# A change to a kernel

A Trainium2 kernel in raw Bass. Each change is traced through the code before it is run; then its result is given, and at the end why.

## The inputs

From the reference program:

~~~python
kernel_name = 'mk_flamingo_gated_d1_seqx_r4_439fe1'
~~~

The reference program's inputs, by name, type and shape:

~~~text
x: float32 [8, 256, 512]
ctx_2048: float32 [8, 256, 512]
g_xattn: float32 [1]
g_ffn: float32 [1]
L0_xattn_Wq: float32 [1024, 512]
L0_xattn_Wk: float32 [512, 128]
L0_xattn_Wv: float32 [512, 128]
L0_xattn_Wsk: float32 [512, 128]
L0_xattn_Wsv: float32 [512, 128]
L0_xattn_Wo: float32 [512, 512]
L0_ffn_w_router: float32 [512, 128]
L0_ffn_w_gate: float32 [512, 2048]
L0_ffn_w_up: float32 [512, 2048]
L0_ffn_w_down: float32 [256, 512]
L0_ffn_amplitudes: float32 [128, 8, 2]
L0_ffn_expert_scale: float32 [128]
L0_ffn_shared_w_gate: float32 [512, 512]
L0_ffn_shared_w_up: float32 [512, 512]
L0_ffn_shared_w_down: float32 [512, 512]
~~~

## The kernel

This version passes the check below. Parts that the changes do not touch are left out, as marked.

~~~python
from contextlib import ExitStack
import numpy as np
import concourse.bass as bass
from concourse import mybir
ALU = mybir.AluOpType
ACT = mybir.ActivationFunctionType
AX = mybir.AxisListType
F32 = mybir.dt.float32
F32R = mybir.dt.float32r
P = 128
B, T, HID = 8, 256, 512
H, HK = 32, 8
G = H // HK
D = HID // H
W = 64
NB = T // W
HC = HID // P
TB = T // P
NT = B * TB
# ... lines 20 to 25 stand in the diff
FS = 512
FFN_EPS = 1e-8
NG = 4
GT = B * T // NG
def wait_alone(eng, sem, value, passed):
    eng.wait_ge(sem, value)
    eng.sem_inc(passed, 1)
def newton_rsqrt(dve, done, count, var_eps, root, rstd, tmp):
    def link(ins):
        count[0] += 1
        ins.then_inc(done, 1)
        dve.wait_ge(done, count[0])
    link(dve.reciprocal(rstd, root))
    link(dve.tensor_tensor(tmp, rstd, rstd, ALU.mult))
    link(dve.tensor_tensor(tmp, tmp, var_eps, ALU.mult))
    link(dve.tensor_scalar(tmp, tmp, -0.5, 1.5, ALU.mult, ALU.add))
    link(dve.tensor_tensor(rstd, rstd, tmp, ALU.mult))
def build_attention(nc, ctx, a, X, ident, x1_stats):
    def sb(name, shape, dt=F32):
        return ctx.enter_context(nc.sbuf_tensor(name, shape, dt))
    def ps(name, shape):
        return ctx.enter_context(nc.psum_tensor(name, shape, F32))
    def sem(name):
        return ctx.enter_context(nc.semaphore(name))
    WQ = {h: sb(f"wq_{h}", [P, 2 * HC, HID], F32R) for h in ("hi", "lo")}
    WKV = {h: sb(f"wkv_{h}", [P, 4, HC, P], F32R) for h in ("hi", "lo")}
    WO = {h: sb(f"wo_{h}", [P, HC, HID], F32R) for h in ("hi", "lo")}
    ctx_rows = sb("ctx_rows", [P, TB, HID])
    xn = sb("xn", [P, TB, HID])
    AT = {h: sb(f"actT_{h}", [P, 2 * HC, T], F32R) for h in ("hi", "lo")}
    Q = {h: sb(f"qT_{h}", [P, 2, NB, 2, W], F32R) for h in ("hi", "lo")}
    K = {h: sb(f"kT_{h}", [P, NB, 2, W], F32R) for h in ("hi", "lo")}
    KM = {h: sb(f"kmask_{h}", [P, 2, NB * 2 * W], F32R) for h in ("hi", "lo")}
    VT = sb("vT", [P, NB, 2, W])
    VA = sb("v_ones", [P, NB, HK, 2 * D])
    bias = sb("bias", [P, HK * 2, 4 * W])
    SC = sb("scores_sb", [P, RING, 2, 4 * W])
    NM = sb("neg_max", [P, RING, 2])
    PT = sb("probsT", [P, 2, 2 * NB, G, W])
    OS = sb("oT_sums", [P, T])
    RI = sb("inv_sums", [P, TB, G])
    O = sb("o_rows", [P, TB, HID])
    OT = {h: sb(f"oT_{h}", [P, TB, HC, P], F32R) for h in ("hi", "lo")}
    stage = PT[:, :, :, :, :].rearrange("p b h r q -> p (b h r q)").rearrange("p (s n) -> p s n", s=4)
    rel_pen = SC[:, 0, :, :]
    head_rows = sb("head_rows", [P, HK])
    slopes = sb("slopes", [P, 2 * HK])
    stats = sb("stats", [P, NT, 6])
    mv = sb("mean_var", [P, NT, 2])
    var_eps = sb("var_eps", [P, NT])
# ... lines 76 to 93 stand in the diff
    v_turned, v_ready, km_ready = sem("v_turned"), sem("v_ready"), sem("km_ready")
    scores_mm, sc_done, exp_done, probs_t = sem("scores_mm"), sem("sc_done"), sem("exp_done"), sem("probs_t")
# ... lines 96 to 103 stand in the diff
    wo_d = a["L0_xattn_Wo"].rearrange("(c p) n -> p c n", p=P)
    kv_d = [a[f"L0_xattn_{n}"].rearrange("(c p) n -> p c n", p=P) for n in ("Wsk", "Wk", "Wsv", "Wv")]
    def q_order(part, c):
        return part[:, c, :].rearrange("p (r g d) -> p g r d", r=G, g=HK)
    halves = []
    for c in range(2 * HC):
        halves.append((wq_d[:, c, :], {h: q_order(WQ[h], c) for h in WQ}, ("g r d", dict(g=HK, r=G))))
    for m in range(4):
        halves.append((kv_d[m], {h: WKV[h][:, m] for h in WKV}, ("c n", dict(c=HC))))
    for c in range(HC):
        halves.append((wo_d[:, c, :], {h: WO[h][:, c, :] for h in WO}, None))
    def raw(n):
        v = stage[:, (n // 2) % 4, (n % 2) * HID:(n % 2 + 1) * HID]
        shape = halves[n][2]
        return v.rearrange(f"p ({shape[0]}) -> p {shape[0]}", **shape[1]) if shape else v
    def probs_out(eng, nce, b, u):
        g, i = divmod(u, NB)
        if i < 2 and g >= 2:
            eng.wait_ge(pv_mm, b * HK + g - 1)
        eng.wait_ge(probs_t, b * UNITS + u + 1)
        first = 1 if i == 0 else 0
        dst = PT[:, g % 2, 2 * i + first:2 * i + 2].rearrange("p h r q -> p (h r q)")
        src = PX[:, u % 2, first:2].rearrange("p h k q -> p (h k q)")
        if u % 2 == 0:
# ... lines 128 to 159 stand in the diff
                    pool.wait_ge(proj_lo, b * 5 + 5)
                if g >= 2:
                    pool.wait_ge(scores_mm, b * UNITS + NB * (g - 1))
                for h in ("hi", "lo"):
# ... lines 164 to 221 stand in the diff
        def link(ins):
# ... lines 223 to 330 stand in the diff
        def turn_probs(b, u):
            g, i = divmod(u, NB)
            pe.wait_ge(exp_done, b * 2 * UNITS + 2 * u + 2)
            if u >= 2:
                pe.wait_ge(pt_done[u % 2], b * UNITS // 2 + u // 2)
            first = 1 if i == 0 else 0
            for h in range(first, 2):
                for pp in range(2):
                    ins = pe.transpose(PX[:, u % 2, h, pp, :], SC[:, u % RING, pp, (h - first) * P:(h - first + 1) * P],
                                       ident[:])
            ins.then_inc(probs_t, 1)
        def times_v(b, g):
            if g == 0:
                pe.wait_ge(v_ready, b + 1)
# ... lines 345 to 351 stand in the diff
                    ins = pe.matmul(PO[32 * r:32 * r + 2 * D, j * W:j * W + n], VA[:, j, g, :],
                                    PT[:, g % 2, 2 * j + 1:2 * j + 1 + n // W, r, :],
                                    start=j == 0, stop=j == NB - 1, skip_group_check=True)
# ... lines 355 to 416 stand in the diff
    def ps(name, shape):
        return ctx.enter_context(nc.psum_tensor(name, shape, F32))
    def sem(name):
        return ctx.enter_context(nc.semaphore(name))
    TOK = B * T
    XT = {h: sb(f"xnT_{h}", [P, HC, TOK], F32R) for h in ("hi", "lo")}
    big = sb("big", [P, 4, TOK])
    hT = big[:, :, :]
    mixed, cB = big[:, 0:2, :], big[:, 2, :]
    WB = {h: sb(f"w_{h}", [P, 2, 2, 4 * P], F32R) for h in ("hi", "lo")}
    raw = sb("w_raw", [P, 2, 2, 4 * P])
    DL = {h: sb(f"down_{h}", [P, 2, 4, P], F32R) for h in ("hi", "lo")}
    PR_ = sb("probs", [P, NT, E + 4])
    left = sb("probs_left", [P, NT * (E + 4)])
    probs_left = left[:, :].rearrange("p (t e) -> p t e", t=NT)
    coeffT = left[:, 0:TOK]
    SG = sb("silu_gate", [P, 2, GT])
    BS = sb("basis", [P, 2, GT])
    xn, logitsT = BS, SG
    MR = sb("mix_column", [P, P])
    amp = sb("amp", [P, KB, 2])
    amp2 = sb("amp2", [P, KB])
    mix = sb("mix", [P, KB])
    escale = sb("escale", [P, 1])
    col = {n: sb(n, [P, 1]) for n in ("mix_sum", "gate_f", "tanh_gate_f")}
    mv = sb("mean_var1", [P, NT, 2])
    ln = {n: sb(n, [P, NT]) for n in ("var_eps1", "root1", "rstd1", "tmp1")}
    top8 = sb("top8", [P, NT, 8])
    per_tile = {n: sb(n, [P, NT]) for n in ("row_max", "row_sum", "row_inv", "top_sum", "top_inv")}
    PT = ps("ps_turn", [P, 2, GT])
    PG = ps("ps_gate", [P, 2, GT])
    PU = ps("ps_up", [P, 2, GT])
    consts_in, chain, root_done, tg_done = sem("f_consts"), sem("f_chain"), sem("f_root"), sem("f_tg")
    ve_done, ready = sem("f_var"), sem("f_ready")
    raw_in = [sem("raw_in0"), sem("raw_in1")]
    w_hi, w_lo = sem("w_hi_done"), sem("w_lo_done")
    xn_ready, xn_t, xT_hi, xT_lo = sem("f_xn"), sem("f_xnT"), sem("f_xT_hi"), sem("f_xT_lo")
    router_mm, logits_out, logits_t, logits_in = sem("router_mm"), sem("logits_out"), sem("logits_t"), sem("logits_in")
    shifted, exp_done, coeff_done, coeff_t, coeff_out = (
        sem("shifted"), sem("f_exp"), sem("coeff_done"), sem("coeff_t"), sem("coeff_out"))
    gate_mm, up_mm, silu_done, prod_done, basis_done, acc_done = (
        sem("gate_mm"), sem("up_mm"), sem("silu_done"), sem("prod_done"), sem("basis_done"), sem("acc_done"))
    mr_ready, cb_mm, cb_out = sem("mr_ready"), sem("cb_mm"), sem("cb_out")
    sd_hi, sd_lo, sd_mm, sd_out = sem("sd_hi"), sem("sd_lo"), sem("sd_mm"), sem("sd_out")
    d_hi, d_lo, d_mm, d_out, stored = sem("d_hi"), sem("d_lo"), sem("d_mm"), sem("d_out"), sem("stored")
# ... lines 462 to 469 left out
    def _(sp):
        for dst, src in ((amp[:], a["L0_ffn_amplitudes"]), (escale[:], a["L0_ffn_expert_scale"].rearrange("(e o) -> e o", o=1)),
                         (col["gate_f"][:], a["g_ffn"].partition_broadcast(P))):
            sp.dma_start(dst, src).then_inc(consts_in, 16)
        def load(idx, slot, first, second):
            if not isinstance(idx, int) or idx >= 2:
                sp.wait_ge(w_lo, (idx - 1) * 2)
            sp.dma_start(raw[:, slot, 0, :].rearrange("p (c n) -> p c n", c=first.shape[1])
                         if first.shape[1] * first.shape[2] == 4 * P else
                         raw[:, slot, 0, 0:2 * P].rearrange("p (c n) -> p c n", c=2), first).then_inc(raw_in[slot], 16)
            sp.dma_start(raw[:, slot, 1, :].rearrange("p (c n) -> p c n", c=second.shape[1])
                         if second.shape[1] * second.shape[2] == 4 * P else
                         raw[:, slot, 0, 2 * P:4 * P].rearrange("p (c n) -> p c n", c=2), second).then_inc(raw_in[slot], 16)
# ... lines 483 to 496 left out
        with sp.Fori(0, NT) as t:
            sp.wait_ge(d_out, t + 1)
            sp.dma_start(out_t[:, bass.ds(t, 1)], X[:, bass.ds(t, 1), :]).then_inc(stored, 16)
        sp.wait_ge(stored, 16 * NT)
# ... lines 501 to 503 left out
    def _(pool):
        pool.memset(PR_[:, :, E:E + 4], -5.0).then_inc(ready, 1)
        def split_lo(idx, slot, width=4 * P):
            pool.wait_ge(w_hi, idx * 2 + 2)
            for half in range(2):
                h, lo = (half, 0) if width == 4 * P else (0, half * width)
                where = (slice(None), slot, h, slice(lo, lo + width))
                pool.tensor_tensor(WB["lo"][where], raw[where], WB["hi"][where].bitcast(F32),
                                   ALU.subtract).then_inc(w_lo, 1)
# ... lines 513 to 515 left out
        pool.wait_ge(sd_hi, NT)
        pool.wait_ge(sd_lo, NT)
        pool.memset(mixed, 0.0).then_inc(ready, 1)
        pool.wait_ge(ready, 2)
        def add_up(e, i):
            for t in range(NG):
                pool.wait_ge(basis_done, e * NG + t + 1)
                dst = mixed[:, i, t * GT:(t + 1) * GT]
                pool.tensor_tensor(dst, dst, BS[:, t % 2, :], ALU.add).then_inc(acc_done, 1)
# ... lines 525 to 529 left out
    def _(act):
        def split_hi(idx, slot, used=None, width=4 * P):
            act.wait_ge(raw_in[slot], (idx - slot) * 16 + 32)
            if used:
                act.wait_ge(*used)
            for half in range(2):
                h, lo = (half, 0) if width == 4 * P else (0, half * width)
                where = (slice(None), slot, h, slice(lo, lo + width))
                act.activation(WB["hi"][where], raw[where], ACT.Copy).then_inc(w_hi, 1)
        act.wait_ge(consts_in, 48)
        act.activation(col["tanh_gate_f"][:], col["gate_f"][:], ACT.Tanh).then_inc(tg_done, 1)
        split_hi(0, 0, width=2 * P)
        split_hi(1, 1)
        act.wait_ge(ve_done, 1)
        act.activation(ln["root1"][:], ln["var_eps1"][:], ACT.Sqrt).then_inc(root_done, 1)
        with act.Fori(0, NT // 2) as p:
            for s in range(2):
                act.wait_ge(xn_t, p * 2 + s + 1)
                act.activation(at_tile(XT["hi"], p * 2 + s), PT[:, s, :].rearrange("p (c n) -> p c n", c=HC),
                               ACT.Copy).then_inc(xT_hi, 1)
# ... lines 550 to 575 left out
            act.activation(DL["hi"][:, s, 0:chunks, :], at_tile(src, t), ACT.Copy).then_inc(done, 1)
# ... lines 577 to 614 left out
    def _(dve):
        count = [0]
        def link(ins):
            count[0] += 1
            ins.then_inc(chain, 1)
            dve.wait_ge(chain, count[0])
# ... lines 621 to 634 left out
        with dve.Fori(0, NT // 2) as p:
            for s in range(2):
                one = bass.ds(p * 2 + s, 1)
# ... lines 638 to 641 left out
                dve.tensor_tensor(at_tile(XT["lo"], p * 2 + s), PT[:, s, :].rearrange("p (c n) -> p c n", c=HC),
                                  at_tile(XT["hi"], p * 2 + s).bitcast(F32), ALU.subtract).then_inc(xT_lo, 1)
# ... lines 644 to 693 left out
            dve.tensor_tensor(DL["lo"][:, s, 0:chunks, :], at_tile(src, t), DL["hi"][:, s, 0:chunks, :].bitcast(F32),
                              ALU.subtract).then_inc(lo, 1)
        def add_rows(mm, done, t, s):
            row = X[:, bass.ds(t, 1), :].rearrange("p o d -> p (o d)")
# ... lines 698 to 736 left out
    def _(pe):
# ... lines 738 to 743 left out
        def proj(out, stat, mov, chunks):
            n = [(c, s, m) for c in range(chunks) for s, m in PASSES]
            for j, (c, s, m) in enumerate(n):
                ins = pe.matmul(out, stat(s, c), mov(m, c), start=j == 0, stop=j == len(n) - 1)
            return ins
# ... lines 749 to 831 left out
def build(nc, a, out):
    with ExitStack() as whole:
        X = whole.enter_context(nc.sbuf_tensor("x_rows", [P, NT, HID], F32))
        ident = whole.enter_context(nc.sbuf_tensor("ident", [P, P], F32))
        x1_stats = whole.enter_context(nc.sbuf_tensor("x1_stats", [P, NT, 6], F32))
# ... lines 837 to 866 left out
~~~

## The check

Each version is built for the chip and then run in the instruction-level simulator with its race detector on. The run must end, and the outputs must be finite and agree with the reference within bounds. A version can fail by a data race, a semaphore race, a deadlock, NaN or inf, wrong values, a read of memory that it has not written, or a refusal by the build. The simulator fills memory that was never written with NaN and refuses most reads of bytes that still belong to an earlier tile.

## Change 1, to the kernel above

~~~diff
--- before.py
+++ after.py
@@ -20,6 +20,7 @@
 UNITS = HK * NB
 RING = 4
 LN_EPS = 1e-5
+BANKS = 3
 MASKED = -3.0e38
 PASSES = (("hi", "hi"), ("lo", "hi"), ("hi", "lo"))
 E, TOPK, KB, FI = 128, 4, 8, 256
@@ -76,18 +77,17 @@
     root = sb("root", [P, NT])
     rstd = sb("rstd", [P, NT])
     tmp = sb("tmp", [P, NT])
-    eps = sb("eps", [P, 1])
     gate = sb("gate", [P, 1])
     tg = sb("tanh_gate", [P, 1])
     PJ = ps("ps_proj", [P, 2, HID])
-    PS = ps("ps_scores", [P, 2, 2, 4 * W])
+    PS = ps("ps_scores", [P, BANKS, 2, 4 * W])
     PX = ps("ps_probsT", [P, 2, 2, 2, P])
-    PO = ps("ps_oT", [P, HID])
-    PN = ps("ps_o", [P, HID])
-    consts_in, weights_in, x_in, ctx_in = sem("consts_in"), sem("weights_in"), sem("x_in"), sem("ctx_in")
+    PON = ps("ps_o", [P, 2, T])
+    PO, PN = PON[:, 0, :], PON[:, 1, :]
+    consts_in, ident_in, x_in, ctx_in = sem("consts_in"), sem("ident_in"), sem("x_in"), sem("ctx_in")
     stage_in = [sem(f"stage_in{s}") for s in range(4)]
-    weights_hi, weights_lo, chain, root_done, tg_done = (
-        sem("weights_hi"), sem("weights_lo"), sem("chain"), sem("root_done"), sem("tg_done"))
+    weights_hi, chain, root_done, tg_done = sem("weights_hi"), sem("chain"), sem("root_done"), sem("tg_done")
+    weights_lo = [sem("weights_lo_pool"), sem("weights_lo_dve")]
     pool_ready, dve_passed = sem("pool_ready"), sem("dve_passed")
     xn_ready, prep_t, prep_hi, prep_lo = sem("xn_ready"), sem("prep_t"), sem("prep_hi"), sem("prep_lo")
     proj_mm, proj_hi, proj_lo = sem("proj_mm"), sem("proj_hi"), sem("proj_lo")
@@ -96,8 +96,8 @@
     pt_done = [sem("pt_done_act"), sem("pt_done_dve")]
     pv_mm, oT_out, o_turned, inv_done, o_done = (
         sem("pv_mm"), sem("oT_out"), sem("o_turned"), sem("inv_done"), sem("o_done"))
-    oT_mm, oT_hi, oT_lo, wo_mm, x1_done, st_done = (
-        sem("oT_mm"), sem("oT_hi"), sem("oT_lo"), sem("wo_mm"), sem("x1_done"), sem("st_done"))
+    oT_mm, oT_hi, oT_lo, wo_mm, x1_done, ve_done = (
+        sem("oT_mm"), sem("oT_hi"), sem("oT_lo"), sem("wo_mm"), sem("x1_done"), sem("ve_done"))
     x_t = a["x"].rearrange("b (t p) d -> p b t d", p=P)
     ctx_t = a["ctx_2048"].rearrange("b (t p) d -> p b t d", p=P)
     wq_d = a["L0_xattn_Wq"].rearrange("(c p) n -> p c n", p=P)
@@ -128,32 +128,49 @@
             nce.activation(dst, src, ACT.Copy).then_inc(pt_done[0], 1)
         else:
             nce.tensor_copy(dst, src).then_inc(pt_done[1], 1)
+    def wait_split(eng, n):
+        eng.wait_ge(weights_lo[n % 2], n // 2 + 1)
+    def split_lo(eng, n):
+        eng.wait_ge(weights_hi, n + 1)
+        eng.tensor_tensor(halves[n][1]["lo"], raw(n), halves[n][1]["hi"].bitcast(F32),
+                          ALU.subtract).then_inc(weights_lo[n % 2], 1)
+    def tile_columns(i):
+        src, t = i // TB, i % TB
+        return slice(None), slice(src * HC, (src + 1) * HC), slice(t * P, (t + 1) * P)
+    def row(view, n):
+        return view[:, bass.ds(n, 1), :].rearrange("p o d -> p (o d)")
+    TURN, OUT = 2, 3
+    PV, PV_OUT, TURN_O, NORM = 7, 8, 9, 10
+    PREP = [6, 10, 14, 18]
     block = ctx.enter_context(nc.Block())
     @block.sync
     def _(sp):
+        sp.dma_start(ctx_rows[:], ctx_t[:, 0]).then_inc(ctx_in, 16)
+        sp.dma_start(ident[:], a["identity"]).then_inc(ident_in, 16)
         sp.dma_start(X[:, 0:TB, :], x_t[:, 0]).then_inc(x_in, 16)
-        sp.dma_start(ctx_rows[:], ctx_t[:, 0]).then_inc(ctx_in, 16)
-        for dst, src in ((ident[:], a["identity"]), (head_rows[:], a["head_rows"]), (slopes[:], a["slopes"]),
-                         (rel_pen, a["rel_pen"]), (gate[:], a["g_xattn"].partition_broadcast(P))):
-            sp.dma_start(dst, src).then_inc(consts_in, 16)
         for n in range(len(halves)):
             if n >= 8:
-                sp.wait_ge(weights_lo, n - 8 + 2 - n % 2)
+                wait_split(sp, n - 8)
             src = halves[n][0]
             dst = stage[:, (n // 2) % 4, (n % 2) * HID:(n % 2 + 1) * HID]
             if len(src.shape) == 3:
                 dst = dst.rearrange("p (c n) -> p c n", c=HC)
             sp.dma_start(dst, src).then_inc(stage_in[(n // 2) % 4], 16)
-            if n < B - 1:
-                sp.dma_start(X[:, TB * (n + 1):TB * (n + 2), :], x_t[:, n + 1]).then_inc(x_in, 16)
+            if n == 7:
+                for dst, src in ((head_rows[:], a["head_rows"]), (slopes[:], a["slopes"]), (rel_pen, a["rel_pen"]),
+                                 (gate[:], a["g_xattn"].partition_broadcast(P))):
+                    sp.dma_start(dst, src).then_inc(consts_in, 16)
+        for n in range(1, B):
+            sp.dma_start(X[:, TB * n:TB * (n + 1), :], x_t[:, n]).then_inc(x_in, 16)
         with sp.Fori(0, B - 1) as b:
             sp.wait_ge(prep_t, b * 4 + 2)
             sp.dma_start(ctx_rows[:], ctx_t[:, bass.ds(b + 1, 1)].rearrange("p b t d -> p (b t) d")).then_inc(ctx_in, 16)
     @block.gpsimd
     def _(pool):
         pool.memset(VA[:], 1.0).then_inc(pool_ready, 1)
-        pool.memset(eps[:], LN_EPS).then_inc(pool_ready, 1)
-        pool.wait_ge(consts_in, 80)
+        for n in range(0, len(halves), 2):
+            split_lo(pool, n)
+        pool.wait_ge(consts_in, 64)
         with pool.Fori(0, B) as b:
             for g in range(HK):
                 if g == 0:
@@ -164,58 +181,103 @@
                     pool.tensor_tensor(KM[h][:, g % 2, :], K[h][:].bitcast(F32).rearrange("p j s w -> p (j s w)"),
                                        head_rows[:, g:g + 1].broadcast_to([P, NB * 2 * W]),
                                        ALU.mult).then_inc(km_ready, 1)
+    def probs_out(eng, nce, b, u):
+        g, i = divmod(u, NB)
+        if i < 2 and g >= 2:
+            eng.wait_ge(pv_mm, b * HK + g - 1)
+        eng.wait_ge(probs_t, b * UNITS + u + 1)
+        first = 1 if i == 0 else 0
+        dst = PT[:, g % 2, 2 * i + first:2 * i + 2].rearrange("p h r q -> p (h r q)")
+        src = PX[:, u % 2, first:2].rearrange("p h k q -> p (h k q)")
+        if u % 2 == 0:
+            nce.activation(dst, src, ACT.Copy).then_inc(pt_done[0], 1)
+        else:
+            nce.tensor_copy(dst, src).then_inc(pt_done[1], 1)
     @block.scalar
     def _(act):
-        act.wait_ge(pool_ready, 2)
-        act.wait_ge(consts_in, 80)
+        def split_hi(n):
+            act.wait_ge(stage_in[(n // 2) % 4], 32 * (n // 8) + 16 * (n % 2) + 16)
+            act.activation(halves[n][1]["hi"], raw(n), ACT.Copy).then_inc(weights_hi, 1)
+        def prep(b, i):
+            act.wait_ge(prep_t, b * 4 + i + 1)
+            act.activation(AT["hi"][tile_columns(i)], PJ[:, i % 2, :].rearrange("p (c n) -> p c n", c=HC),
+                           ACT.Copy).then_inc(prep_hi, 1)
+        def proj_out(b, n):
+            act.wait_ge(proj_mm, b * 6 + n + 1)
+            if n < 4:
+                act.activation(Q["hi"][:, n // 2, :, n % 2, :],
+                               PJ[:, n % 2, 0:T].rearrange("p (i w) -> p i w", i=NB), ACT.Copy).then_inc(proj_hi, 1)
+            else:
+                dst = K["hi"] if n == 4 else VT
+                act.activation(dst[:].rearrange("p j s w -> p s j w"),
+                               PJ[:, n % 2, :].rearrange("p (s j w) -> p s j w", s=2, j=NB),
+                               ACT.Copy).then_inc(proj_hi, 1)
+        def exps(b, s):
+            n = 2 * W if s % NB == 0 else 4 * W
+            for pp in range(2):
+                act.wait_ge(sc_done, b * 2 * UNITS + 2 * s + pp + 1)
+                act.activation(SC[:, s % RING, pp, 0:n], SC[:, s % RING, pp, 0:n], ACT.Exp,
+                               bias=NM[:, s % RING, pp:pp + 1], scale=-1.0).then_inc(exp_done, 1)
+        def pv_out(b, g):
+            act.wait_ge(pv_mm, b * HK + g + 1)
+            if g >= 1:
+                act.wait_ge(o_turned, b * HK + g)
+            act.activation(OS[:], PO, ACT.Copy).then_inc(oT_out, 1)
+        def oT_high(b, t):
+            act.wait_ge(oT_mm, b * TB + t + 1)
+            act.activation(OT["hi"][:, t], PX[:, t].rearrange("p h k n -> p (h k) n"), ACT.Copy).then_inc(oT_hi, 1)
+        def boundary(b, before, after):
+            if before:
+                pv_out(b - 1, HK - 2)
+                probs_out(act, nc.scalar, b - 1, UNITS - 2)
+            if after:
+                proj_out(b, 0)
+                proj_out(b, 1)
+            if before:
+                pv_out(b - 1, HK - 1)
+            if after:
+                proj_out(b, 2)
+                proj_out(b, 3)
+            if before:
+                for t in range(TB):
+                    oT_high(b - 1, t)
+            if after:
+                proj_out(b, 4)
+                proj_out(b, 5)
+        def units(b, last):
+            for s in range(UNITS):
+                exps(b, s)
+                if s >= OUT and (s - OUT) % 2 == 0:
+                    probs_out(act, nc.scalar, b, s - OUT)
+                g, r = divmod(s - PV_OUT, NB)
+                if r == 0 and g >= 0:
+                    pv_out(b, g)
+                if not last and s - 1 in PREP:
+                    prep(b + 1, PREP.index(s - 1))
+        act.wait_ge(ve_done, 1)
+        act.activation(root[:, 0:TB], var_eps[:, 0:TB], ACT.Sqrt).then_inc(root_done, 1)
+        prep(0, 0)
+        prep(0, 1)
+        for n in range(4):
+            split_hi(n)
+        prep(0, 2)
+        prep(0, 3)
+        for n in range(4, 12):
+            split_hi(n)
+        act.wait_ge(ve_done, 2)
+        act.activation(root[:, TB:NT], var_eps[:, TB:NT], ACT.Sqrt).then_inc(root_done, 1)
+        boundary(0, False, True)
+        for n in range(12, len(halves)):
+            split_hi(n)
+        act.wait_ge(consts_in, 64)
         act.activation(tg[:], gate[:], ACT.Tanh).then_inc(tg_done, 1)
-        def split_hi(n):
-            act.wait_ge(stage_in[(n // 2) % 4], 32 * (n // 8) + 32)
-            for_part = halves[n][1]["hi"]
-            act.activation(for_part, raw(n), ACT.Copy).then_inc(weights_hi, 1)
-        for n in range(8):
-            split_hi(n)
-        act.wait_ge(st_done, 1)
-        act.activation(root[:], var_eps[:], ACT.Sqrt).then_inc(root_done, 1)
-        for n in range(8, len(halves)):
-            split_hi(n)
-        with act.Fori(0, B) as b:
-            for i in range(4):
-                act.wait_ge(prep_t, b * 4 + i + 1)
-                src, t = i // 2, i % 2
-                act.activation(AT["hi"][:, src * HC:(src + 1) * HC, t * P:(t + 1) * P],
-                               PJ[:, i % 2, :].rearrange("p (c n) -> p c n", c=HC), ACT.Copy).then_inc(prep_hi, 1)
-            for n in range(6):
-                act.wait_ge(proj_mm, b * 6 + n + 1)
-                if n < 4:
-                    act.activation(Q["hi"][:, n // 2, :, n % 2, :],
-                                   PJ[:, n % 2, 0:T].rearrange("p (i w) -> p i w", i=NB), ACT.Copy).then_inc(proj_hi, 1)
-                else:
-                    dst = K["hi"] if n == 4 else VT
-                    act.activation(dst[:].rearrange("p j s w -> p s j w"),
-                                   PJ[:, n % 2, :].rearrange("p (s j w) -> p s j w", s=2, j=NB),
-                                   ACT.Copy).then_inc(proj_hi, 1)
-            for s in range(UNITS + 12):
-                if s < UNITS:
-                    i = s % NB
-                    n = 2 * W if i == 0 else 4 * W
-                    for pp in range(2):
-                        act.wait_ge(sc_done, b * 2 * UNITS + 2 * s + pp + 1)
-                        act.activation(SC[:, s % RING, pp, 0:n], SC[:, s % RING, pp, 0:n], ACT.Exp,
-                                       bias=NM[:, s % RING, pp:pp + 1], scale=-1.0).then_inc(exp_done, 1)
-                u = s - 3
-                if 0 <= u < UNITS and u % 2 == 0:
-                    probs_out(act, nc.scalar, b, u)
-                g, r = divmod(s - 8, NB)
-                if r == 0 and 0 <= g < HK:
-                    act.wait_ge(pv_mm, b * HK + g + 1)
-                    if g >= 1:
-                        act.wait_ge(o_turned, b * HK + g)
-                    act.activation(OS[:], PO[:, 0:T], ACT.Copy).then_inc(oT_out, 1)
-            for t in range(TB):
-                act.wait_ge(oT_mm, b * TB + t + 1)
-                act.activation(OT["hi"][:, t], PJ[:, t, :].rearrange("p (c n) -> p c n", c=HC),
-                               ACT.Copy).then_inc(oT_hi, 1)
+        units(0, False)
+        with act.Fori(1, B - 1) as b:
+            boundary(b, True, True)
+            units(b, False)
+        boundary(B - 1, True, True)
+        units(B - 1, True)
+        boundary(B, True, False)
     @block.vector
     def _(dve):
         count = [0]
@@ -223,108 +285,191 @@
             count[0] += 1
             ins.then_inc(chain, 1)
             dve.wait_ge(chain, count[0])
-        dve.wait_ge(consts_in, 80)
+        def row_stats(first, last):
+            for t in range(first, last):
+                dve.wait_ge(x_in, 16 * (t // TB + 1))
+                link(dve.bn_stats(stats[:, t, :], X[:, t, :]))
+                ins = dve.bn_aggr(mv[:, t, :], stats[:, t, :])
+            link(ins)
+            ts = slice(first, last)
+            dve.tensor_scalar(var_eps[:, ts], mv[:, ts, 1], LN_EPS, None, ALU.add).then_inc(ve_done, 1)
+        def inverse_roots(first, last):
+            dve.wait_ge(root_done, 1 if first == 0 else 2)
+            ts = slice(first, last)
+            newton_rsqrt(dve, chain, count, var_eps[:, ts], root[:, ts], rstd[:, ts], tmp[:, ts])
+        def normalise(b, t):
+            one = bass.ds(b * TB + t, 1)
+            dve.tensor_scalar(xn[:, t, :], row(X, b * TB + t), mv[:, one, 0], rstd[:, one],
+                              ALU.subtract, ALU.mult).then_inc(xn_ready, 1)
+        def prep(b, i):
+            dve.wait_ge(prep_hi, b * 4 + i + 1)
+            dve.tensor_tensor(AT["lo"][tile_columns(i)], PJ[:, i % 2, :].rearrange("p (c n) -> p c n", c=HC),
+                              AT["hi"][tile_columns(i)].bitcast(F32), ALU.subtract).then_inc(prep_lo, 1)
+        def proj_out(b, n):
+            dve.wait_ge(proj_hi, b * 6 + n + 1)
+            if n < 4:
+                dve.tensor_tensor(Q["lo"][:, n // 2, :, n % 2, :],
+                                  PJ[:, n % 2, 0:T].rearrange("p (i w) -> p i w", i=NB),
+                                  Q["hi"][:, n // 2, :, n % 2, :].bitcast(F32), ALU.subtract).then_inc(proj_lo, 1)
+            else:
+                dve.tensor_tensor(K["lo"][:].rearrange("p j s w -> p s j w"),
+                                  PJ[:, n % 2, :].rearrange("p (s j w) -> p s j w", s=2, j=NB),
+                                  K["hi"][:].bitcast(F32).rearrange("p j s w -> p s j w"),
+                                  ALU.subtract).then_inc(proj_lo, 1)
+        def maxima(b, s):
+            g, i = divmod(s, NB)
+            n = 2 * W if i == 0 else 4 * W
+            if s >= RING:
+                dve.wait_ge(probs_t, b * UNITS + s - RING + 1)
+            wait_alone(dve, scores_mm, b * UNITS + s + 1, dve_passed)
+            for pp in range(2):
+                dve.tensor_tensor_reduce(SC[:, s % RING, pp, 0:n], PS[:, s % BANKS, pp, 0:n],
+                                         bias[:, 2 * g + pp, 4 * W - n:4 * W], -float(D) ** -0.5, 3e38,
+                                         ALU.add, ALU.min, NM[:, s % RING, pp:pp + 1]).then_inc(sc_done, 1)
+        def norm(b, g):
+            dve.wait_ge(o_turned, b * HK + g + 1)
+            v = PN.rearrange("p (t r e) -> p t r e", t=TB, r=G)
+            dve.reciprocal(RI[:], v[:, :, :, D]).then_inc(inv_done, 1)
+            dve.wait_ge(inv_done, b * HK + g + 1)
+            dve.tensor_tensor(O[:, :, g * G * D:(g + 1) * G * D].rearrange("p t (r d) -> p t r d", r=G),
+                              v[:, :, :, 0:D], RI[:].unsqueeze(3).broadcast_to([P, TB, G, D]),
+                              ALU.mult).then_inc(o_done, 1)
+        def oT_low(b, t):
+            dve.wait_ge(oT_hi, b * TB + t + 1)
+            dve.tensor_tensor(OT["lo"][:, t], PX[:, t].rearrange("p h k n -> p (h k) n"),
+                              OT["hi"][:, t].bitcast(F32), ALU.subtract).then_inc(oT_lo, 1)
+        def residual(b, t):
+            x1 = row(X, b * TB + t)
+            dve.wait_ge(wo_mm, b * TB + t + 1)
+            dve.scalar_tensor_tensor(out=x1, in0=PS[:, t].rearrange("p k n -> p (k n)"), scalar=tg[:, 0:1],
+                                     in1=x1, op0=ALU.mult, op1=ALU.add).then_inc(x1_done, 1)
+            dve.wait_ge(x1_done, b * TB + t + 1)
+            dve.bn_stats(row(x1_stats, b * TB + t), x1)
+        def boundary(b, before, after):
+            if before:
+                probs_out(dve, nc.vector, b - 1, UNITS - 3)
+                norm(b - 1, HK - 2)
+                probs_out(dve, nc.vector, b - 1, UNITS - 1)
+            if after:
+                for n in range(3):
+                    proj_out(b, n)
+            if before:
+                norm(b - 1, HK - 1)
+            if after:
+                proj_out(b, 3)
+            if before:
+                for t in range(TB):
+                    oT_low(b - 1, t)
+            if after:
+                proj_out(b, 4)
+            if before:
+                for t in range(TB):
+                    residual(b - 1, t)
+            if after:
+                dve.wait_ge(v_turned, b + 1)
+                dve.tensor_copy(VA[:, :, :, 0:D], PJ[:, 0, :].rearrange("p (j g d) -> p j g d", j=NB, g=HK)
+                                ).then_inc(v_ready, 1)
+        def units(b, last):
+            for s in range(UNITS):
+                maxima(b, s)
+                if s >= OUT and (s - OUT) % 2 == 1:
+                    probs_out(dve, nc.vector, b, s - OUT)
+                g, r = divmod(s - NORM, NB)
+                if r == 0 and g >= 0:
+                    norm(b, g)
+                if not last:
+                    if s < TB:
+                        normalise(b + 1, s)
+                    if s - 2 in PREP:
+                        prep(b + 1, PREP.index(s - 2))
+        row_stats(0, TB)
+        inverse_roots(0, TB)
+        for t in range(TB):
+            normalise(0, t)
+        prep(0, 0)
+        prep(0, 1)
+        split_lo(dve, 1)
+        split_lo(dve, 3)
+        prep(0, 2)
+        prep(0, 3)
+        for n in range(5, 12, 2):
+            split_lo(dve, n)
+        dve.wait_ge(consts_in, 64)
         for k in range(2 * HK):
             ins = dve.scalar_tensor_tensor(out=bias[:, k, :], in0=rel_pen[:, 0, :], scalar=slopes[:, k:k + 1],
                                            in1=rel_pen[:, 1, :], op0=ALU.mult, op1=ALU.add)
         link(ins)
-        def split_lo(n):
-            dve.wait_ge(weights_hi, n + 1)
-            dve.tensor_tensor(halves[n][1]["lo"], raw(n), halves[n][1]["hi"].bitcast(F32),
-                              ALU.subtract).then_inc(weights_lo, 1)
-        for n in range(8):
-            split_lo(n)
-        for t in range(NT):
-            dve.wait_ge(x_in, 16 * (t // TB + 1))
-            link(dve.bn_stats(stats[:, t, :], X[:, t, :]))
-            ins = dve.bn_aggr(mv[:, t, :], stats[:, t, :])
-        link(ins)
-        dve.wait_ge(pool_ready, 2)
-        link(dve.tensor_scalar(var_eps[:], mv[:, :, 1], LN_EPS, None, ALU.add))
-        dve.tensor_copy(tmp[:], var_eps[:]).then_inc(st_done, 1)
-        dve.wait_ge(root_done, 1)
-        newton_rsqrt(dve, chain, count, var_eps[:], root[:], rstd[:], tmp[:])
-        for n in range(8, len(halves)):
-            split_lo(n)
+        row_stats(TB, NT)
+        boundary(0, False, True)
+        inverse_roots(TB, NT)
+        for n in range(13, len(halves), 2):
+            split_lo(dve, n)
+        dve.wait_ge(pool_ready, 1)
         dve.wait_ge(tg_done, 1)
-        with dve.Fori(0, B) as b:
-            for t in range(TB):
-                dve.tensor_scalar(xn[:, t, :], X[:, bass.ds(b * TB + t, 1), :].rearrange("p o d -> p (o d)"),
-                                  mv[:, bass.ds(b * TB + t, 1), 0], rstd[:, bass.ds(b * TB + t, 1)],
-                                  ALU.subtract, ALU.mult).then_inc(xn_ready, 1)
-            for i in range(4):
-                dve.wait_ge(prep_hi, b * 4 + i + 1)
-                src, t = i // 2, i % 2
-                where = (slice(None), slice(src * HC, (src + 1) * HC), slice(t * P, (t + 1) * P))
-                dve.tensor_tensor(AT["lo"][where], PJ[:, i % 2, :].rearrange("p (c n) -> p c n", c=HC),
-                                  AT["hi"][where].bitcast(F32), ALU.subtract).then_inc(prep_lo, 1)
-            for n in range(5):
-                dve.wait_ge(proj_hi, b * 6 + n + 1)
-                if n < 4:
-                    dve.tensor_tensor(Q["lo"][:, n // 2, :, n % 2, :],
-                                      PJ[:, n % 2, 0:T].rearrange("p (i w) -> p i w", i=NB),
-                                      Q["hi"][:, n // 2, :, n % 2, :].bitcast(F32), ALU.subtract).then_inc(proj_lo, 1)
-                else:
-                    dve.tensor_tensor(K["lo"][:].rearrange("p j s w -> p s j w"),
-                                      PJ[:, n % 2, :].rearrange("p (s j w) -> p s j w", s=2, j=NB),
-                                      K["hi"][:].bitcast(F32).rearrange("p j s w -> p s j w"),
-                                      ALU.subtract).then_inc(proj_lo, 1)
-            dve.wait_ge(v_turned, b + 1)
-            dve.tensor_copy(VA[:, :, :, 0:D], PJ[:, 0, :].rearrange("p (j g d) -> p j g d", j=NB, g=HK)
-                            ).then_inc(v_ready, 1)
-            for s in range(UNITS + 12):
-                if s < UNITS:
-                    g, i = divmod(s, NB)
-                    n = 2 * W if i == 0 else 4 * W
-                    if s >= RING:
-                        dve.wait_ge(probs_t, b * UNITS + s - RING + 1)
-                    wait_alone(dve, scores_mm, b * UNITS + s + 1, dve_passed)
-                    for pp in range(2):
-                        dve.tensor_tensor_reduce(SC[:, s % RING, pp, 0:n], PS[:, s % 2, pp, 0:n],
-                                                 bias[:, 2 * g + pp, 4 * W - n:4 * W], -float(D) ** -0.5, 3e38,
-                                                 ALU.add, ALU.min, NM[:, s % RING, pp:pp + 1]).then_inc(sc_done, 1)
-                u = s - 3
-                if 0 <= u < UNITS and u % 2 == 1:
-                    probs_out(dve, nc.vector, b, u)
-                g, r = divmod(s - 10, NB)
-                if r == 0 and 0 <= g < HK:
-                    dve.wait_ge(o_turned, b * HK + g + 1)
-                    v = PN[:, 0:T].rearrange("p (t r e) -> p t r e", t=TB, r=G)
-                    dve.reciprocal(RI[:], v[:, :, :, D]).then_inc(inv_done, 1)
-                    dve.wait_ge(inv_done, b * HK + g + 1)
-                    dve.tensor_tensor(O[:, :, g * G * D:(g + 1) * G * D].rearrange("p t (r d) -> p t r d", r=G),
-                                      v[:, :, :, 0:D], RI[:].unsqueeze(3).broadcast_to([P, TB, G, D]),
-                                      ALU.mult).then_inc(o_done, 1)
-            for t in range(TB):
-                dve.wait_ge(oT_hi, b * TB + t + 1)
-                dve.tensor_tensor(OT["lo"][:, t], PJ[:, t, :].rearrange("p (c n) -> p c n", c=HC),
-                                  OT["hi"][:, t].bitcast(F32), ALU.subtract).then_inc(oT_lo, 1)
-            for t in range(TB):
-                row = X[:, bass.ds(b * TB + t, 1), :].rearrange("p o d -> p (o d)")
-                dve.wait_ge(wo_mm, b * TB + t + 1)
-                dve.scalar_tensor_tensor(out=row, in0=PS[:, t].rearrange("p k n -> p (k n)"), scalar=tg[:, 0:1],
-                                         in1=row, op0=ALU.mult, op1=ALU.add).then_inc(x1_done, 1)
-                dve.wait_ge(x1_done, b * TB + t + 1)
-                dve.bn_stats(x1_stats[:, bass.ds(b * TB + t, 1), :].rearrange("p o d -> p (o d)"), row)
+        units(0, False)
+        with dve.Fori(1, B - 1) as b:
+            boundary(b, True, True)
+            units(b, False)
+        boundary(B - 1, True, True)
+        units(B - 1, True)
+        boundary(B, True, False)
     @block.tensor
     def _(pe):
-        pe.wait_ge(consts_in, 80)
-        pe.wait_ge(weights_lo, len(halves))
-        def proj(out, stat, mov, chunks):
-            n = [(c, s, m) for c in chunks for s, m in PASSES]
-            for j, (c, s, m) in enumerate(n):
-                ins = pe.matmul(out, stat(s, c), mov(m, c), start=j == 0, stop=j == len(n) - 1)
+        def product(out, stat, mov, chunks, before=None):
+            for c in chunks:
+                if before:
+                    before(c)
+                for j, (s, m) in enumerate(PASSES):
+                    ins = pe.matmul(out, stat(s, c), mov(m, c), start=c == chunks[0] and j == 0,
+                                    stop=c == chunks[-1] and j == 2)
             return ins
-        def score(b, s):
+        def prep(b, i):
+            src, t = i // TB, i % TB
+            if src == 0:
+                pe.wait_ge(ctx_in, b * 16 + 16)
+            else:
+                pe.wait_ge(xn_ready, b * TB + t + 1)
+            if i >= 2:
+                pe.wait_ge(prep_lo, b * 4 + i - 1)
+            rows = ctx_rows if src == 0 else xn
+            for c in range(HC):
+                ins = pe.transpose(PJ[:, i % 2, c * P:(c + 1) * P], rows[:, t, c * P:(c + 1) * P], ident[:])
+            ins.then_inc(prep_t, 1)
+        def proj(b, n, first):
+            if n == 0:
+                pe.wait_ge(prep_lo, b * 4 + 4)
+            if n >= 2:
+                pe.wait_ge(proj_lo, b * 5 + n - 1)
+            if n < 4:
+                ins = product(PJ[:, n % 2, 0:T], lambda h, c: WQ[h][:, c, n * P:(n + 1) * P],
+                              lambda h, c: AT[h][:, c, :], range(2 * HC),
+                              (lambda c: wait_split(pe, c)) if first and n == 0 else None)
+            else:
+                for src in range(2):
+                    if first:
+                        wait_split(pe, 2 * HC + 2 * (n - 4) + src)
+                    ins = product(PJ[:, n % 2, src * T:(src + 1) * T],
+                                  lambda h, c: WKV[h][:, 2 * (n - 4) + src, c, :],
+                                  lambda h, c: AT[h][:, src * HC + c, :], range(HC))
+            ins.then_inc(proj_mm, 1)
+        def turn_v(b):
+            pe.wait_ge(proj_hi, b * 6 + 6)
+            pe.wait_ge(proj_lo, b * 5 + 5)
+            for j in range(NB):
+                ins = pe.transpose(PJ[:, 0, j * P:(j + 1) * P], VT[:, j].rearrange("p s w -> p (s w)"), ident[:])
+            ins.then_inc(v_turned, 1)
+        def score(b, s, first):
             g, i = divmod(s, NB)
             n = 2 * W if i == 0 else 4 * W
             if i == 0:
                 pe.wait_ge(km_ready, b * 2 * HK + 2 * (g + 1))
-            if s >= 2:
-                pe.wait_ge(sc_done, b * 2 * UNITS + 2 * (s - 1))
+            if s >= BANKS:
+                pe.wait_ge(sc_done, b * 2 * UNITS + 2 * (s - BANKS + 1))
+            elif s < TB and not first:
+                pe.wait_ge(x1_done, (b - 1) * TB + s + 1)
             for pp in range(2):
                 for j, (sp_, mp) in enumerate(PASSES):
-                    ins = pe.matmul(PS[:, s % 2, pp, 0:n], Q[sp_][:, pp, i].rearrange("p r w -> p (r w)"),
+                    ins = pe.matmul(PS[:, s % BANKS, pp, 0:n], Q[sp_][:, pp, i].rearrange("p r w -> p (r w)"),
                                     KM[mp][:, g % 2, (i + 1) * 2 * W - n:(i + 1) * 2 * W],
                                     start=j == 0, stop=j == 2)
             ins.then_inc(scores_mm, 1)
@@ -345,7 +490,7 @@
             for e in range(2):
                 pe.wait_ge(pt_done[e], b * UNITS // 2 + 2 * (g + 1))
             if g >= 1:
-                pe.wait_ge(oT_out, b * HK + g)
+                pe.wait_ge(o_done, b * HK + g)
             for j in range(NB):
                 n = min(2 * W, T - j * W)
                 for r in range(G):
@@ -355,62 +500,73 @@
             ins.then_inc(pv_mm, 1)
         def turn_o(b, g):
             pe.wait_ge(oT_out, b * HK + g + 1)
-            if g >= 1:
-                pe.wait_ge(o_done, b * HK + g)
             for t in range(TB):
                 ins = pe.transpose(PN[:, t * P:(t + 1) * P], OS[:, t * P:(t + 1) * P], ident[:])
             ins.then_inc(o_turned, 1)
-        with pe.Fori(0, B) as b:
-            for i in range(4):
-                src, t = i // 2, i % 2
-                if src == 0:
-                    pe.wait_ge(ctx_in, b * 16 + 16)
-                else:
-                    pe.wait_ge(xn_ready, b * TB + t + 1)
-                if i >= 2:
-                    pe.wait_ge(prep_lo, b * 4 + i - 1)
-                rows = ctx_rows if src == 0 else xn
-                for c in range(HC):
-                    ins = pe.transpose(PJ[:, i % 2, c * P:(c + 1) * P], rows[:, t, c * P:(c + 1) * P], ident[:])
-                ins.then_inc(prep_t, 1)
-            pe.wait_ge(prep_lo, b * 4 + 4)
-            for n in range(4):
-                if n >= 2:
-                    pe.wait_ge(proj_lo, b * 5 + n - 1)
-                proj(PJ[:, n % 2, 0:T], lambda h, c: WQ[h][:, c, n * P:(n + 1) * P], lambda h, c: AT[h][:, c, :],
-                     range(2 * HC)).then_inc(proj_mm, 1)
-            for n in range(4, 6):
-                pe.wait_ge(proj_lo, b * 5 + n - 1)
-                for src in range(2):
-                    ins = proj(PJ[:, n % 2, src * T:(src + 1) * T],
-                               lambda h, c: WKV[h][:, 2 * (n - 4) + src, c, :],
-                               lambda h, c: AT[h][:, src * HC + c, :], range(HC))
-                ins.then_inc(proj_mm, 1)
-            pe.wait_ge(proj_hi, b * 6 + 6)
-            pe.wait_ge(proj_lo, b * 5 + 5)
-            for j in range(NB):
-                ins = pe.transpose(PJ[:, 0, j * P:(j + 1) * P], VT[:, j].rearrange("p s w -> p (s w)"), ident[:])
-            ins.then_inc(v_turned, 1)
-            for s in range(UNITS + 12):
-                if s < UNITS:
-                    score(b, s)
-                if 0 <= s - 2 < UNITS:
-                    turn_probs(b, s - 2)
-                g, r = divmod(s - 7, NB)
-                if r == 0 and 0 <= g < HK:
+        def boundary(b, before, after):
+            first = not before
+            if before:
+                turn_probs(b - 1, UNITS - 2)
+                turn_o(b - 1, HK - 2)
+            if after:
+                proj(b, 0, first)
+            if before:
+                turn_probs(b - 1, UNITS - 1)
+            if after:
+                proj(b, 1, first)
+            if before:
+                times_v(b - 1, HK - 1)
+            if after:
+                proj(b, 2, first)
+            if before:
+                turn_o(b - 1, HK - 1)
+            if after:
+                proj(b, 3, first)
+            if before:
+                pe.wait_ge(o_done, (b - 1) * HK + HK)
+                for t in range(TB):
+                    for c in range(HC):
+                        ins = pe.transpose(PX[:, t].rearrange("p h k n -> p (h k) n")[:, c, :],
+                                           O[:, t, c * P:(c + 1) * P], ident[:])
+                    ins.then_inc(oT_mm, 1)
+            if after:
+                proj(b, 4, first)
+                proj(b, 5, first)
+            if before:
+                for t in range(TB):
+                    pe.wait_ge(oT_lo, (b - 1) * TB + t + 1)
+                    product(PS[:, t].rearrange("p k n -> p (k n)"), lambda h, c: OT[h][:, t, c, :],
+                            lambda h, c: WO[h][:, c, :], range(HC)).then_inc(wo_mm, 1)
+            if after:
+                turn_v(b)
+        def units(b, first, last):
+            for s in range(UNITS):
+                score(b, s, first)
+                if s >= TURN:
+                    turn_probs(b, s - TURN)
+                g, r = divmod(s - PV, NB)
+                if r == 0 and g >= 0:
                     times_v(b, g)
-                g, r = divmod(s - 9, NB)
-                if r == 0 and 0 <= g < HK:
+                g, r = divmod(s - TURN_O, NB)
+                if r == 0 and g >= 0:
                     turn_o(b, g)
-            pe.wait_ge(o_done, b * HK + HK)
-            for t in range(TB):
-                for c in range(HC):
-                    ins = pe.transpose(PJ[:, t, c * P:(c + 1) * P], O[:, t, c * P:(c + 1) * P], ident[:])
-                ins.then_inc(oT_mm, 1)
-            for t in range(TB):
-                pe.wait_ge(oT_lo, b * TB + t + 1)
-                proj(PS[:, t].rearrange("p k n -> p (k n)"), lambda h, c: OT[h][:, t, c, :],
-                     lambda h, c: WO[h][:, c, :], range(HC)).then_inc(wo_mm, 1)
+                if not last and s in PREP:
+                    if s == PREP[0]:
+                        pe.wait_ge(v_ready, b + 1)
+                    prep(b + 1, PREP.index(s))
+        pe.wait_ge(ident_in, 16)
+        for i in range(4):
+            prep(0, i)
+        boundary(0, False, True)
+        units(0, True, False)
+        for n in range(3 * HC, 4 * HC):
+            wait_split(pe, n)
+        with pe.Fori(1, B - 1) as b:
+            boundary(b, True, True)
+            units(b, False, False)
+        boundary(B - 1, True, True)
+        units(B - 1, False, True)
+        boundary(B, True, False)
 def build_ffn(nc, ctx, a, X, ident, x1_stats, out):
     def sb(name, shape, dt=F32):
         return ctx.enter_context(nc.sbuf_tensor(name, shape, dt))
~~~

### Trace

1. Hunks in order.
- `BANKS = 3`; `eps` removed; `PS` goes from 2 to 3 banks; `PO` and `PN` become halves of one bank, `PON`.
- `weights_lo` becomes two semaphores; `ident_in` and `ve_done` are new; `consts_in` totals 64.
- SP: new load order, `wait_split`, X loads after the weights.
- Pool: `split_lo` for even n. `probs_out` is defined a second time with identical text.
- ACT, DVE, PE: batches become `boundary` plus `units`. The prep of b+1 runs inside the units of b. The O transposes move from `PJ` to `PX`. `times_v` waits on `o_done`, and `turn_o` loses that wait.

2. PSUM space. `PJ` 2×2 KiB, `PS` 3×2 KiB, `PX` 2×2 KiB and `PON` 2×256×4 = 2 KiB make 2+3+2+1 = 8 banks. That fits exactly.

3. Can PE, ACT and DVE meet in the shared bank of `PO`/`PN`? `times_v(g)` waits `o_done >= b*8+g`, so norm(g-1) has left PN. pv_out(g) waits `pv_mm`. turn_o(g) waits `oT_out >= b*8+g+1`, so ACT has left PO. norm(g) waits `o_turned`. This is one strict chain PE, ACT, PE, DVE. `times_v(b,0)` has no `o_done` wait of its own, but PE passed `pe.wait_ge(o_done, (b - 1) * HK + HK)` in the boundary.

4. Do the written bits survive the sharing? The PV group starts at j=0 and ends at j=3 before any PN transpose. The Trainium skill's PSUM page says a start clears the bits of the whole bank in that quadrant, so columns 128:192 at j=1 overwrite as intended, and PN data stays intact. No group is open across a transpose.

5. `PS` ring. s=3 waits sc_done b*64+2, the two halves of unit 0; s=31 waits b*64+58, units 0..28. s=0,1 in b>=1 wait x1_done (b-1)*2+s+1, the residual reads. s=2 has no wait: bank 2 last held unit 29, and `turn_probs(b-1,31)` waited exp_done for all 64, which follow sc_done. The Wo product into PS[0], PS[1] (units 30, 31) rests on that same wait.

6. `PX` reuse. u=30 waits pt_done[0] (b-1)*16+15, from u=28, done by ACT at s=31. u=31 waits pt_done[1] likewise, from u=29, the first line of the DVE boundary. The O transposes follow `times_v(b-1,7)`, which waited both at (b-1)*16+16. turn_probs(b,0) and (b,1) come after PE waited `oT_lo` for both t, and that follows `oT_hi`.

7. Coverage of units. ACT probs_out reaches u=28 at s=31, then 30; DVE reaches 27 at s=30, then 29 and 31. times_v has g=6 at s=31 and 7 in the boundary. pv_out, turn_o and norm have g=5 at s=28, 29, 30, then 6 and 7. Nothing is missing or doubled.

8. Is there a cycle in the boundary? PE turn_o(6) needs ACT pv_out(6), the first there. PE times_v(7) needs ACT probs_out(30), DVE norm(6) and probs_out(31), all reachable after turn_o(6) and turn_probs(31). PE proj2 needs proj_lo of n=0. turn_o(7) needs pv_out(7), which follows ACT proj_out 1. proj5 needs DVE proj_out(3), after norm(7). Wo needs oT_low. turn_v needs proj_out(4), placed before the residual. No cycle. In the units, times_v(g) at s=7+4g needs norm(g-1) at DVE s=6+4g, which needs turn_o(g-1) at PE s=5+4g. That runs through.

9. Early prep. PE at s=6 waits `v_ready`, freeing PJ[0]; PJ[1] was freed by proj_hi 6 in `turn_v`. i=2 at s=14 needs prep_lo from DVE s=8; i=3 at s=18 needs DVE s=12. xn is overwritten at DVE s=0,1 after all four prep_hi of b, which follow its transposes. AT is rewritten only after prep_t, later on PE than the projections of b. ctx_rows reload waits prep_t b*4+2.

10. Start-up. SP n=8..15 wait for splits 0..7. ACT does splits 0..11, then waits ve_done 2, which needs all X loads; these need only splits up to 7. Splits 12..15 follow ACT proj_out(0,5). Pool finishes split 14 before its first `KM`, on which score(0,0) waits. PE waits splits 8..11 for K and V and 12..15 before the first Wo. No loop.

11. `stage` aliases `PT`. The first PT write follows probs_t, exp_done, sc_done, scores_mm and km_ready, hence Pool's even splits. sc_done on DVE comes after split 15. Closed by km_ready and sc_done.

12. `split_hi` now waits 16 for an even n below 8 (48 from n = 8) while DMAs n and n+1 share `stage_in`. Is that a semaphore race? The skill's DMA page warns that two in-flight DMAs on one semaphore can fill each other's count, so on silicon this is weak. Under the check, the passing version already used 8 SP loads in flight on `x_in` with waits of 16, 32 and so on, the same shape. That shows the detector orders increments of one issuing queue. A residual risk remains.

13. The DVE copy into `VA` in boundary(0) comes before `dve.wait_ge(pool_ready, 1)`. Does anything order it after the Pool memset? The copy waits `v_turned`; PE reached it through wait_split of n=0,2,..,10; Pool increments `weights_lo[0]` after the memset in its queue. Each Q7 core is strict FIFO and completion needs all eight, so a later split's completion implies the memset's. Ordered transitively.

14. Statistics. `var_eps` uses an immediate, so `eps` has no reader. ACT waits `ve_done`, DVE waits `root_done`, and Newton is linked. rstd for t=2..15 is ready before units(0) normalises batch 1. Counts 1 and 2 are right.

15. Operands. Pool subtracts SBUF tensors only. Residual and norm take one PSUM tensor input each. The K reload follows the last `km_ready`, through PE's score(b-1,28).

16. Weighing: no certain fault appears. The riskiest new accesses are the even-n read of `raw(n)` at a count of 16 or 48, matched by `x_in`, and the `VA` copy, closed by `wait_split` before `v_turned`. The forecast is a pass, with a semaphore race as the main alternative.

Verdict before the run: it passes the check (chance of passing: 77 in 100).

### Result

The version failed with a semaphore race.

~~~text
SemaphoreRace: Activation (I-186) waits for semaphore $104 stage_in0 >= 16, which can be met by SP (I-55) (incremented it to 16) and also by SP (I-56) (incremented it to 32): on hardware the wait may pass after either.
~~~

## Trying a fix

Step 12 named this race, then cleared it wrongly: Activation's 16 on `stage_in0` can be filled by SP's I-55 (16) or I-56 (32), loads 0 and 1. Each half needs its own semaphore. The `x_in` precedent fails too: loads 1 to 7 now fly together under `row_stats(TB, NT)`.

~~~diff
--- before.py
+++ after.py
@@ -86,5 +86,5 @@
     PO, PN = PON[:, 0, :], PON[:, 1, :]
     consts_in, ident_in, x_in, ctx_in = sem("consts_in"), sem("ident_in"), sem("x_in"), sem("ctx_in")
-    stage_in = [sem(f"stage_in{s}") for s in range(4)]
+    stage_in = [sem(f"stage_in{s}") for s in range(8)]
     weights_hi, chain, root_done, tg_done = sem("weights_hi"), sem("chain"), sem("root_done"), sem("tg_done")
     weights_lo = [sem("weights_lo_pool"), sem("weights_lo_dve")]
@@ -156,5 +156,5 @@
             if len(src.shape) == 3:
                 dst = dst.rearrange("p (c n) -> p c n", c=HC)
-            sp.dma_start(dst, src).then_inc(stage_in[(n // 2) % 4], 16)
+            sp.dma_start(dst, src).then_inc(stage_in[n % 8], 16)
             if n == 7:
                 for dst, src in ((head_rows[:], a["head_rows"]), (slopes[:], a["slopes"]), (rel_pen, a["rel_pen"]),
@@ -197,5 +197,5 @@
     def _(act):
         def split_hi(n):
-            act.wait_ge(stage_in[(n // 2) % 4], 32 * (n // 8) + 16 * (n % 2) + 16)
+            act.wait_ge(stage_in[n % 8], 16 * (n // 8) + 16)
             act.activation(halves[n][1]["hi"], raw(n), ACT.Copy).then_inc(weights_hi, 1)
         def prep(b, i):
@@ -288,5 +288,5 @@
         def row_stats(first, last):
             for t in range(first, last):
-                dve.wait_ge(x_in, 16 * (t // TB + 1))
+                dve.wait_ge(x_in, 16 * (last // TB))
                 link(dve.bn_stats(stats[:, t, :], X[:, t, :]))
                 ins = dve.bn_aggr(mv[:, t, :], stats[:, t, :])
~~~

Load n+8 follows split n, so each `stage_in` semaphore has one load in flight and its waits are 16, then 32. `row_stats` waits for 16, then for all 128; the later X loads follow DVE's split 1, hence the first wait. They need only splits 0 to 7, so no loop arises. Four semaphores are added. A hidden fault in the reordered engines, such as the `VA` copy, is the main risk. Chance of passing: 80 in 100.

The patched version passed the check.

The run confirms that the patched lines pass together; the `x_in` hunk was not tested alone, and nothing ran on a chip. The patch cures the reported race; it also closes the race on `x_in`, which follows from the code but which no message reported. It gives up overlap: `row_stats(TB, NT)` now starts only when all eight X loads have landed. "Each half needs its own semaphore" is too strong: the old sum, `32 * (n // 8) + 32`, would serve as well (not run), since load 8 then follows a wait that counted loads 0 and 1.

## Why change 1 failed

Points settled from the tools' source decide it: among equal DMA increments like these of 16 that can still be in flight at the wait, an uncounted one is safe only if ordered after the wait or after the counted increments. The old sum counted both loads of a pair. The old `x_in` waits followed `split_lo(7)`, whose load SP issued after all X loads; that this is why they passed is inferred. In the change DVE waits, ahead of those `x_in` waits, for no load issued after X loads 1 to 7. By the skill's DMA page completion is not FIFO per issuing engine, so a chip could split or average stale bytes.

The trace in hindsight. Step 12 went wrong at "That shows the detector orders increments of one issuing queue". It inferred this only from `x_in` having passed, although DVE used to reach those waits behind eight weight splits. The direct comparison was the old line `32 * (n // 8) + 32`, which counted both loads; the new term `16 * (n % 2)` gave that up.

Step 12 also missed load 8. SP issued it after split 0 alone, so its increment could help meet the wait of 32 for n=1 (not run). In the patched version `stage_in[n % 8]` removes that too, since load 8 no longer shares a semaphore with load 1. Step 16 carried the error on with "matched by `x_in`".

To carry over. When a wait counts only part of the increments that can be in flight on its semaphore, check that every other increment is ordered after the wait or after the counted ones. Check it again when a change lowers the count or moves the wait or the loads. For DMA loads, sharing one issuing queue does not give that order.
